# A change to a kernel

A Trainium2 kernel in raw Bass. Each change is traced through the code before it is run; then its result is given, and at the end why.

## The inputs

From the reference program:

~~~python
kernel_name = 'mk_macaron_d1_jaxref_r4_58db85'
~~~

The reference program's inputs, by name, type and shape:

~~~text
L0_attn_hidden_states: float32 [2, 1024, 512]
L0_attn_W_in: float32 [8512, 512]
L0_attn_conv_w: float32 [4352, 1, 4]
L0_attn_conv_b: float32 [4352]
L0_attn_dt_bias: float32 [64]
L0_attn_A_log: float32 [64]
L0_attn_D_param: float32 [64]
L0_attn_norm_w: float32 [4096]
L0_attn_W_out: float32 [512, 4096]
L0_ffn_router_w: float32 [8, 512]
L0_ffn_wg: float32 [8, 512, 256]
L0_ffn_wu: float32 [8, 512, 256]
L0_ffn_wd: float32 [8, 256, 512]
L0_ffn_sg_w: float32 [512, 256]
L0_ffn_sg_b: float32 [256]
L0_ffn_su_w: float32 [512, 256]
L0_ffn_su_b: float32 [256]
L0_ffn_sd_w: float32 [256, 512]
L0_ffn_sd_b: float32 [512]
~~~

## The kernel

This version passes the check below. Parts that the changes do not touch are left out, as marked.

~~~python
from contextlib import ExitStack
import concourse.bass as bass
from concourse import mybir
F32 = mybir.dt.float32
F32R = mybir.dt.float32r
BF16 = mybir.dt.bfloat16
I32 = mybir.dt.int32
ALU = mybir.AluOpType
ACT = mybir.ActivationFunctionType
AX = mybir.AxisListType
P = 128
D = 512
KT = D // P
BLK = 512
TPB = BLK // P
LN_EPS = 1e-5
class Sems:
    def __init__(self, nc, ctx, phase):
        self.nc, self.ctx, self.phase = nc, ctx, phase
    def __call__(self, name):
        return self.ctx.enter_context(self.nc.semaphore(f"{self.phase}_{name}"))
# ... lines 22 to 31 left out
def link(eng, sem, base=0):
    n = [0]
    def done(ins):
        n[0] += 1
        ins.then_inc(sem, 1)
        eng.wait_ge(sem, base + n[0])
    return done
class LayerNorm:
    def __init__(self, nc, ctx, sem, tiles, x_tile, xt_hi, xt_lo, ident, psum, xn=None):
        self.tiles, self.blocks = tiles, tiles // TPB
        self.x_tile, self.xt_hi, self.xt_lo, self.ident, self.psum = x_tile, xt_hi, xt_lo, ident, psum
        def sb(name, shape):
            return ctx.enter_context(nc.sbuf_tensor(f"{sem.phase}_{name}", shape, F32))
# ... lines 45 to 54 left out
    def stats(self, eng, call, b, loaded=None):
# ... lines 56 to 67 left out
    def root(self, eng, call, b):
        s = slice(b * TPB, b * TPB + TPB)
        eng.wait_ge(self.s_var, call * self.blocks + b + 1)
        eng.activation(self.roots[:, s], self.var[:, s], ACT.Sqrt).then_inc(self.s_root, 1)
    def normalise(self, eng, call, b):
        self.scale(eng, call, b)
        for t in range(b * TPB, b * TPB + TPB):
            self.rows(eng, call, t)
            if t > b * TPB:
                self.low(eng, call, t - 1)
        self.low(eng, call, b * TPB + TPB - 1)
    def scale(self, eng, call, b):
        s = slice(b * TPB, b * TPB + TPB)
        eng.wait_ge(self.s_root, call * self.blocks + b + 1)
        refine_rsqrt(eng, link(eng, self.s_chain, (call * self.blocks + b) * 5), self.rstd[:, s],
                     self.roots[:, s], self.var[:, s], self.tmp[:, s])
    def rows(self, eng, call, t):
        if t >= 2:
            eng.wait_ge(self.s_tr, call * self.tiles + t - 1)
        eng.tensor_scalar(self.xn[:, t % 2, :], self.x_tile(t), self.moments[:, t, 0:1],
                          self.rstd[:, t:t + 1], ALU.subtract, ALU.mult).then_inc(self.s_xn, 1)
    def low(self, eng, call, t):
        eng.wait_ge(self.s_hi, call * self.tiles + t + 1)
        c = slice(t * P, t * P + P)
        eng.tensor_tensor(self.xt_lo[:, :, c], self.psum(t), self.xt_hi[:, :, c].bitcast(F32),
                          ALU.subtract).then_inc(self.s_lo, 1)
    def high(self, eng, call, tiles):
        for t in tiles:
            eng.wait_ge(self.s_tr, call * self.tiles + t + 1)
            eng.activation(self.xt_hi[:, :, t * P:(t + 1) * P], self.psum(t), ACT.Copy).then_inc(self.s_hi, 1)
    def transposes(self, eng, call, tiles):
        T = self.tiles
        for t in tiles:
            eng.wait_ge(self.s_xn, call * T + t + 1)
            if t >= 2:
                eng.wait_ge(self.s_lo, call * T + t - 1)
            for k in range(KT):
                last = eng.transpose(self.psum(t)[:, k, :], self.xn[:, t % 2, k * P:(k + 1) * P],
                                     self.ident)
            last.then_inc(self.s_tr, 1)
# ... lines 108 to 118 left out
def ffn_phase(nc, phase, x, hidden, w, out, slots_in, slots_out, sem):
    E, _, I = w["wg"].shape
    IT = I // P
    T = x.shape[1]
    NB = T // TPB
# ... lines 124 to 132 left out
    XS, YS, GROUP, GROUPS = 3, 2, 4, 4
    BIG = 3.0e38
    ctx = ExitStack()
    with ctx:
        own = Sems(nc, ctx, phase)
        def sb(name, shape, dt=F32):
            return ctx.enter_context(nc.sbuf_tensor(f"{phase}_{name}", shape, dt))
        def ps(name, shape):
            return ctx.enter_context(nc.psum_tensor(f"{phase}_{name}", shape, F32))
# ... lines 142 to 151 left out
        ident = sb("ident", [P, P])
        one, pause = sb("one", [P, 1]), sb("pause", [P, 1])
# ... lines 154 to 161 left out
        var, root, rstd, tmp, shift = (sb(n, [P, T]) for n in ("var", "root", "rstd", "tmp", "shift"))
# ... lines 163 to 167 left out
        best, first, weight = sb("best", [P, 2, T]), sb("first", [P, 2, T]), sb("weight", [P, 2, T])
# ... lines 169 to 197 left out
        s_low, s_rank, s_both, s_counted, s_route, s_tab = (sem("low"), sem("rank"), sem("both"), sem("counted"),
                                                            sem("route"), sem("tab"))
        s_scat = own("scat")
        s_xs = [sem(f"xs{i}") for i in range(XS)]
# ... lines 202 to 402 left out
            def rows(t):
                if t % TPB == 0:
                    act.wait_ge(s_chain, 6 * (t // TPB + 1))
                act.activation(xn[:, t, :], x[:, t, :], ACT.Identity, bias=shift[:, t:t + 1],
                               scale=rstd[:, t:t + 1]).then_inc(s_xn, 1)
# ... lines 408 to 498 left out
            def stats(b):
                if hidden is not None:
                    dve.wait_ge(s_x[b], 16)
                n = b * 2 * TPB
                for t in range(TPB):
                    dve.bn_stats(stat[:, t, :], x[:, b * TPB + t, :]).then_inc(s_stat, 1)
                for t in range(TPB):
                    dve.wait_ge(s_stat, n + t + 1)
                    dve.bn_aggr(moments[:, b * TPB + t, :], stat[:, t, :]).then_inc(s_stat, 1)
                dve.wait_ge(s_stat, n + 2 * TPB)
                s = slice(b * TPB, (b + 1) * TPB)
                dve.tensor_scalar(var[:, s], moments[:, s, 1], LN_EPS, None, ALU.add).then_inc(s_var, 1)
            def scale(b):
                s = slice(b * TPB, (b + 1) * TPB)
                dve.wait_ge(s_root, b + 1)
                refine_rsqrt(dve, link(dve, s_chain, b * 6), rstd[:, s], root[:, s], var[:, s], tmp[:, s])
                dve.scalar_tensor_tensor(shift[:, s], moments[:, s, 0], -1.0, rstd[:, s], ALU.mult,
                                         ALU.mult).then_inc(s_chain, 1)
# ... lines 517 to 549 left out
            def accumulate(g):
                t = tile_of(g)
                dve.wait_ge(s_dn, g + 1)
                if g >= LAST:
                    dve.wait_ge(s_comb, t + 1 if summed_first(t) else T + t + 1)
                dve.scalar_tensor_tensor(x[:, t, :], p_dn[:, g % 2, :], 0.5, x[:, t, :], ALU.mult,
                                         ALU.add).then_inc(s_acc, 1)
# ... lines 557 to 707 left out
        def _(pe):
# ... lines 709 to 715 left out
            def score(q):
                pe.wait_ge(s_xllo, (q + 1) * TPB)
                if q >= 2:
                    pe.wait_ge(s_logrow, q - 1)
                for k in range(KT):
                    for j, a in enumerate((in_lo, in_hi)):
                        mm = pe.matmul(p_gu[0:2 * E, q % 2, :], router_hl[:, k, :], a[:, 2 + q % 2, k, :],
                                       start=(k == 0 and j == 0), stop=(k == KT - 1 and j == 1))
                mm.then_inc(s_lg, 1)
# ... lines 725 to 780 left out
            def outer(g):
# ... lines 782 to 803 left out
                for k in range(IT):
# ... lines 805 to 807 left out
                    mm = pe.matmul(bank, hl, whi[:, k, :], start=False, stop=(k == IT - 1))
# ... lines 809 to 849 left out
def mamba_phase(nc, phase, x, batches, w, spent):
    DI, _ = w["out_t"].shape
    HEADS = w["dt_bias"].shape[0]
    HD = DI // HEADS
    N = P
    T = x.shape[1] // batches
    NB = T // TPB
    CT = 2
    GC = CT * P
    GH = GC // HD
    G = DI // GC
    CPB = TPB
    UNITS = G * NB
    TAPS = w["conv_w"].shape[2]
    HALO = TAPS - 1
# ... lines 865 to 869 left out
    with ctx:
        sem = Sems(nc, ctx, phase)
        def sb(name, shape, dt=F32):
            return ctx.enter_context(nc.sbuf_tensor(f"{phase}_{name}", shape, dt))
        def ps(name, shape):
            return ctx.enter_context(nc.psum_tensor(f"{phase}_{name}", shape, F32))
        ident = sb("ident", [P, P])
        causal = sb("causal", [P, P])
        ones = sb("ones", [P, 2])
        one = sb("one", [P, 1])
# ... lines 880 to 883 left out
        dt_bias, decay_rate = sb("dt_bias", [P, HEADS]), sb("decay_rate", [P, HEADS])
# ... lines 885 to 889 left out
        bc = sb("bc", [P, 2, T * P])
        b_rows = sb("b_rows", [P, T, N])
# ... lines 892 to 894 left out
        to_end = sb("to_end", [P, T, HEADS])
        exp_last = sb("exp_last", [P, T, HEADS])
        square_sum = sb("square_sum", [P, T * P])
        total = sb("total", [P, T, D])
        var, root, rstd, tmp = (sb(n, [P, T]) for n in ("var", "root", "rstd", "tmp"))
# ... lines 900 to 905 left out
        xdt = sb("xdt", [P, CPB, GH, HD])
        xend = sb("xend", [P, CPB, GH, HD])
        mix = sb("mix", [P, 2, GH, P])
        carry = sb("carry", [P, 2, CT, P])
        rise = sb("rise", [P, 2, CT, 2 * P])
        g_hi, g_lo = sb("g_hi", [P, CT, BLK], F32R), sb("g_lo", [P, CT, BLK], F32R)
        soft_t, soft_m = sb("soft_t", [HEADS, T * P]), sb("soft_m", [P, T * HEADS])
        exp_t = xdt[0:HEADS, :, :, :].rearrange("p c h d -> p (c h d)")
# ... lines 914 to 919 stand in the diff
        norm_rows = staged[0:DI // P, P * TAPS + P:P * TAPS + 2 * P]
        skip_all = total[:, 2, 0:HEADS]
        p_proj = ps("p_proj", [P, CT, BLK])
        p_tr, p_st = ps("p_tr", [P, BLK]), ps("p_st", [P, BLK])
        p_y = ps("p_y", [P, 2, 2, CT, P])
        p_out = ps("p_out", [P, 2, D])
        p_var = p_out[:, 0, 0:2 * T]
        p_taps = p_out[:, 0, 0:TAPS * CONV_TILES].rearrange("p (k j) -> p j k", k=TAPS)
        p_bias = p_out[:, 0, TAPS * CONV_TILES:(TAPS + 1) * CONV_TILES]
        p_norm = p_out[:, 0, (TAPS + 1) * CONV_TILES:(TAPS + 1) * CONV_TILES + DI // P]
        p_y_flat, p_y_next = (p_y[:, i, :, :, :].rearrange("p a h d -> p (a h d)") for i in range(2))
        p_dt_t = (p_tr[0:HEADS, :], p_y_next[0:HEADS, :])
        s_const, s_small, s_rate = sem("const"), sem("small"), sem("rate")
        s_turned, s_vec = sem("turned"), sem("vec")
# ... lines 934 to 936 left out
        s_dt, s_arg, s_u, s_soft, s_cum, s_cumc = (sem("dt"), sem("arg"), sem("u"), sem("soft"), sem("cum"),
                                                   sem("cumc"))
        s_last, s_clamp, s_exps, s_cumt, s_cumtc = (sem("last"), sem("clamp"), sem("exps"), sem("cumt"),
                                                    sem("cumtc"))
        s_brow, s_browc, s_score, s_clear = sem("brow"), sem("browc"), sem("score"), sem("clear")
        s_px, s_pz, s_xtr, s_y2, s_st, s_pout = (
            sem("px"), sem("pz"), sem("xtr"), sem("y2"), sem("st"), sem("pout"))
        s_xraw, s_xs, s_zs, s_exp, s_ghi, s_sq = (sem("xraw"), sem("xs"), sem("zs"), sem("exp"),
                                                  sem("ghi"), sem("sq"))
        s_conv, s_sum, s_g, s_glo, s_xdt, s_mix = (sem("conv"), sem("sum"), sem("g"), sem("glo"),
# ... lines 947 to 952 left out
        s_stored, s_cuml = sem("stored"), [sem(f"cuml{j}") for j in range(2)]
        s_rise = [sem(f"rise{j}") for j in range(2)]
        cum_rows, exp_rows = (nc.dram_tensor(f"{phase}_{n}_rows", [batches, HEADS, T * P], F32).ap()
                              for n in ("cum", "exp"))
        s_var, s_vara, s_root, s_fin, s_add = (sem("var"), sem("vara"), sem("root"), sem("fin"),
                                               sem("add"))
        lns = LayerNorm(nc, ctx, sem, T, None, xt_hi, xt_lo, ident[:, :], None, xn=xs[:, 0, :, :])
        def layer_norm_of(k):
            lns.x_tile = lambda t: x[:, k * T + t, :]
            banks = (p_y_flat, p_st[:, :]) if k == 0 else (p_proj[:, 0, :], p_proj[:, 1, :])
            lns.psum = lambda t: banks[t % 2].rearrange("p (k c) -> p k c", k=KT)
        CLEARS = 1 + CPB
        CONVS = UNITS + NB
# ... lines 966 to 973 stand in the diff
            return gi * PAIR + (k * (G + 1) + 1) * PAIR
        def conv_end(k, gi, b, ct):
            return conv_base(k, gi) + ((ct + 1) * HALO if b == 0 else CT * HALO + (ct + 1) * 2 * HALO)
        def unit(k, gi, b):
            u = gi * NB + b
            return u + k * UNITS, u + NB + k * CONVS
        block = ctx.enter_context(nc.Block())
        @block.sync
        def _(sp):
# ... lines 983 to 995 left out
            def load_cum(k, gi, u, j, first=False):
                if not first:
                    sp.wait_ge(s_exp, gi * (NB * CPB) + ((k * UNITS + u - 1) * CPB + 2 * j + 2))
                at = u % NB * BLK + j * 2 * P
                rows = cum_rows[k, bass.ds(gi * GH + u // NB * GH, GH), at:at + 2 * P]
                sp.dma_start(cum_l[:, j, :, :], rows.partition_broadcast(P)).then_inc(s_cuml[j], 16)
            def load_rise(k, gi, u, j, first=False):
                if not first:
                    sp.wait_ge(s_car, gi * (NB * CPB) + ((k * UNITS + u - 1) * CPB + 2 * j + 2))
                at = u % NB * BLK + j * 2 * P
                rows = exp_rows[k, bass.ds(gi * GH + u // NB * GH, GH), at:at + 2 * P]
# ... lines 1007 to 1010 left out
            for k in range(batches):
                sx, sz = k * (G + 1), k * (4 * G + 2)
                if k == 0:
                    load_in(sx, B0, sz, DT0, HEADS)
                    for rows, src in ((tap_rows, w["conv_w"].rearrange("(j p) a k -> j (p a k)", p=P)),
                                      (bias_rows, w["conv_b"].rearrange("(j p) -> j p", p=P)),
                                      (norm_rows, w["norm_w"].rearrange("(j p) -> j p", p=P)),
                                      (skip_all, w["D_param"].partition_broadcast(P)),
                                      (dt_bias[:, :], w["dt_bias"].partition_broadcast(P)),
                                      (decay_rate[:, :], w["A_log"].partition_broadcast(P))):
                        sp.dma_start(rows, src).then_inc(s_small, 16)
                load_in(sx + 1, X0, sz + 2, Z0)
# ... lines 1023 to 1033 stand in the diff
                with sp.Fori(1, G) as gi:
                    load_in(gi + (sx + 1), gi * GC + X0, gi * 4 + (sz + 2), gi * GC + Z0)
                    load_cum(k, gi, -1, 1)
                    load_rise(k, gi, -1, 0)
                    load_cum(k, gi, 0, 0)
                    load_rise(k, gi, -1, 1)
                    load_cum(k, gi, 0, 1)
# ... lines 1041 to 1050 left out
        def _(pool):
# ... lines 1052 to 1057 left out
            pool.memset(one[:, :], 1.0).then_inc(s_const, 1)
            pool.wait_ge(s_const, 6)
            def low(hi, lo, raw, rounded, n, done):
                pool.wait_ge(rounded, n)
                pool.tensor_tensor(lo, raw, hi.bitcast(F32), ALU.subtract).then_inc(done, 2)
# ... lines 1063 to 1089 left out
            def decay_x(k, gi, b, j, first=False):
                U, V = unit(k, gi, b)
# ... lines 1092 to 1103 left out
            def slot(k, gi, b, first=False, second=False, last=False, group0=False, last_group=False):
                U, V = unit(k, gi, b)
# ... lines 1106 to 1192 left out
        def _(act):
            def first_tap(k, gi, b, ct, dst, tile, first=False):
# ... lines 1195 to 1200 left out
                act.activation(dst, p_proj[:, ct, :], ACT.Identity, bias=conv_bias[:, bass.ds(tile, 1)],
                               scale=taps[:, bass.ds(tile, 1), HALO]).then_inc(s_xraw, 1)
            def tap_x(k, gi, b, ct, young=False):
                U, V = unit(k, gi, b)
                if not young:
                    act.wait_ge(s_g, U * CT - CT)
                first_tap(k, gi, b, ct, xs[:, b, ct, :], gi * CT + ct)
            def tap_bc(k, b, ct):
                first_tap(k, -1, b, ct, bc[:, ct, b * BLK:(b + 1) * BLK], DI // P + ct, first=k == 0)
# ... lines 1210 to 1212 left out
            def silu_z(U, parity, ct, young=False):
                act.wait_ge(s_pz, U * CT + ct + 1)
                if not young:
                    act.wait_ge(s_sqs, U * CT - 2 * CT + ct + 1)
                act.activation(zs[:, parity, ct, :], p_proj[:, ct, :], ACT.Silu).then_inc(s_zs, 1)
            def rms_root(k):
                act.wait_ge(s_vara, k + 1)
                act.activation(root[:, :], var[:, :], ACT.Sqrt).then_inc(s_root, 1)
            def high(U, gi, b, ct, second=False):
                act.wait_ge(s_g, U * CT + ct + 1)
                if not second:
                    act.wait_ge(s_pout, U * TPB)
                act.activation(g_hi[:, ct, :], zs[:, b, ct, :], ACT.Copy,
                               scale=norm_w[:, bass.ds(gi * CT + ct, 1)]).then_inc(s_ghi, 1)
# ... lines 1227 to 1257 left out
            def dt_copy(k, b):
                act.wait_ge(s_dtt, k * NB + b + 1)
                act.activation(dt_t[:, b * BLK:(b + 1) * BLK], p_dt_t[b], ACT.Copy).then_inc(s_dtt_copy, 1)
            def first_round(k, bc=False, z=False, x=False):
                n = (k * (G + 1) + 1) * 16
                if bc:
                    if k > 0:
                        act.wait_ge(s_pz, k * UNITS * CT)
                        act.wait_ge(s_px, k * CONVS * CT)
                    act.wait_ge(s_raw_z, n)
                    act.activation(in_hi[:, CT, :, 0:HEADS], raw_z[:, :, 0:HEADS], ACT.Copy).then_inc(s_round_first, 1)
                    act.wait_ge(s_raw_x, n)
                    for ct in range(CT):
                        act.activation(in_hi[:, ct, :, :], raw_x[:, :, ct * P:(ct + 1) * P],
                                       ACT.Copy).then_inc(s_round_first, 1)
                if z:
                    act.wait_ge(s_dtt, (k + 1) * NB)
                    act.wait_ge(s_raw_z, n + 16)
                    for ct in range(CT):
                        act.activation(in_hi[:, CT + ct, :, :], raw_z[:, :, ct * P:(ct + 1) * P],
                                       ACT.Copy).then_inc(s_round_first, 1)
                if x:
                    act.wait_ge(s_raw_x, n + 16)
                    for ct in range(CT):
                        act.wait_ge(s_px, (k * CONVS + NB - 1) * CT + ct + 1)
                        act.activation(in_hi[:, ct, :, :], raw_x[:, :, ct * P:(ct + 1) * P],
                                       ACT.Copy).then_inc(s_round_first, 1)
            def slot(k, gi, b, first=False, second=False, last=False, last_group=False):
                U, V = unit(k, gi, b)
                gn, bn = (gi, 1) if b == 0 else (gi + 1, 0)
                gp = gi if b == 1 else gi - 1
                more = last and k + 1 < batches
# ... lines 1290 to 1304 left out
                elif not last_group:
                    round_x(k, gi, V, 0)
                if not last:
                    tap_x(k, gn, bn, 1, first)
                exponents(k, gi, b, 3)
                if more:
# ... lines 1311 to 1320 stand in the diff
                if not last:
                    for ct in range(CT):
                        silu_x(k, gn, bn, ct)
                    silu_z(U + 1, 1 - b, 0, first)
                    if b == 0 and not last_group:
                        round_x(k, gi, V, 1)
                    silu_z(U + 1, 1 - b, 1, first)
# ... lines 1328 to 1332 left out
            def vectors():
                act.wait_ge(s_turned, 1)
                act.activation(taps[:, :, :], p_taps, ACT.Copy).then_inc(s_vec, 1)
                act.activation(conv_bias[:, :], p_bias, ACT.Copy).then_inc(s_vec, 1)
                act.activation(norm_w[:, :], p_norm, ACT.Copy).then_inc(s_vec, 1)
                act.wait_ge(s_small, SMALL)
                per = P // HD
                for a in range(per):
                    act.activation(skip[a * HD:(a + 1) * HD, :],
                                   skip_all[a * HD:(a + 1) * HD, :].rearrange("p (j a) -> p j a", a=per)[:, :, a],
                                   ACT.Copy).then_inc(s_vec, 1)
# ... lines 1344 to 1405 stand in the diff
                    slot(k, gi, 0)
                    slot(k, gi, 1)
                slot(k, G - 1, 0, last_group=True)
                slot(k, G - 1, 1, last=True)
            for ct in range(CT):
                high(batches * UNITS - 1, G - 1, NB - 1, ct)
# ... lines 1412 to 1415 left out
        def _(dve):
            def conv_step(k, gi, b, ct, tile, dst, i):
                U, V = unit(k, gi, b)
# ... lines 1419 to 1422 left out
                if i == 1:
                    dve.wait_ge(s_xraw, V * CT + ct + 1)
                else:
                    dve.wait_ge(s_conv, n + per * (i - 2) + 1)
                dve.scalar_tensor_tensor(dst[:, i:BLK], p_proj[:, ct, 0:BLK - i], tap[:, 0, j:j + 1], dst[:, i:BLK],
                                         ALU.mult, ALU.add).then_inc(s_conv, 1)
                if b == 1:
                    if i > 1:
                        dve.wait_ge(s_conv, n + per * (i - 1))
                    dve.scalar_tensor_tensor(dst[:, 0:i], halo[:, ct, HALO - i:HALO], tap[:, 0, j:j + 1], dst[:, 0:i],
                                             ALU.mult, ALU.add).then_inc(s_conv, 1)
            def conv_x(k, gi, b, ct, steps):
                for i in steps:
                    conv_step(k, gi, b, ct, gi * CT + ct, xs[:, b, ct, :], i)
            def gate(k, gi, b):
                U, V = unit(k, gi, b)
                dve.wait_ge(s_sum, U * CPB + CPB)
# ... lines 1440 to 1447 left out
            def accumulate(U, b, t):
                dve.wait_ge(s_pout, U * TPB + t + 1)
                tile = b * TPB + t
                dve.tensor_tensor(total[:, tile, :], p_out[:, t % 2, :], total[:, tile, :],
                                  ALU.add).then_inc(s_acc, 1)
            def stage(k, gi, first=False):
                heads = bass.ds(gi * GH, GH)
                U, _ = unit(k, gi, 0)
                if not first:
                    dve.wait_ge(s_exp, U * CPB)
# ... lines 1458 to 1464 left out
            def times_dt(k, gi, b, j, first=False):
                U, V = unit(k, gi, b)
                heads = bass.ds(gi * GH, GH)
                dve.wait_ge(s_xtr, U * 2 + j + 1)
                if not first:
                    dve.wait_ge(s_y2, U * CPB - CPB + 2 * j + 2)
                    dve.wait_ge(s_xend, U * 2 - 2 + j + 1)
                c = b * CPB + 2 * j
                dve.tensor_tensor(xdt[:, 2 * j:2 * j + 2, :, :],
                                  p_tr[:, :].rearrange("p (c h d) -> p c h d", c=2, h=GH),
                                  dt[:, c:c + 2, heads].unsqueeze(3).broadcast_to([P, 2, GH, HD]),
                                  ALU.mult).then_inc(s_xdt, 1)
            def slot(k, gi, b, first=False, second=False, last=False, group0=False, nearly=False):
                U, V = unit(k, gi, b)
                more = last and k + 1 < batches
# ... lines 1480 to 1482 left out
                def combine(c):
# ... lines 1484 to 1494 left out
                    for ct in range(CT):
                        done = dve.scalar_tensor_tensor(xs[:, b, ct, cols], xs[:, b, ct, cols],
# ... lines 1497 to 1555 left out
                if not last:
                    if b == 1:
                        stage(k, gn)
                    times_dt(k, gn, bn, 0)
                add_carry(3)
                if more:
                    gate(k, gi, b)
# ... lines 1563 to 1572 stand in the diff
                dve.wait_ge(s_var, k + 1)
                dve.tensor_scalar(var[:, :], p_var.rearrange("p (t a) -> p t a", a=2)[:, :, 0],
                                  1.0 / DI, RMS_EPS, ALU.mult, ALU.add).then_inc(s_vara, 1)
            def last_rstd(k):
                dve.wait_ge(s_root, k + 1)
                refine_rsqrt(dve, link(dve, s_fin, k * FIN_STEPS), rstd[:, :], root[:, :], var[:, :], tmp[:, :])
            def finish(k, tiles):
                for t in tiles:
# ... lines 1581 to 1592 stand in the diff
                V0 = k * CONVS
                def conv_bc(b, ct, i):
# ... lines 1595 to 1664 stand in the diff
                with dve.Fori(1, G - 1) as gi:
                    slot(k, gi, 0)
                    slot(k, gi, 1)
                slot(k, G - 1, 0, nearly=True)
                slot(k, G - 1, 1, last=True)
            gate(batches - 1, G - 1, NB - 1)
            gate_low(batches * UNITS - 1, G - 1, NB - 1)
# ... lines 1672 to 1677 left out
        def _(pe):
# ... lines 1679 to 1686 left out
            def project_x(k, gi, b, ct, first=False):
                U, V = unit(k, gi, b)
                if first:
                    pe.wait_ge(s_conv, conv_end(k, -1, 1, ct))
                else:
                    pe.wait_ge(s_zs, U * CT - CT + ct + 1)
                if b == 0:
                    pe.wait_ge(s_split_x, (gi + (k * (G + 1) + 1)) * 4 + 2 * ct + 2)
                project(p_proj[:, ct, :], ct, b).then_inc(s_px, 1)
            def project_z(k, gi, b, ct):
                U, V = unit(k, gi, b)
                pe.wait_ge(s_conv, conv_end(k, gi, b, ct))
                if b == 0:
                    pe.wait_ge(s_split_z, gi * 4 + (k * (4 * G + 2) + 2 * ct + 4))
                project(p_proj[:, ct, :], CT + ct, b).then_inc(s_pz, 1)
            def project_out(k, gi, b, tiles, young=False):
                U, _ = unit(k, gi, b)
                for t in tiles:
# ... lines 1705 to 1710 left out
                    c = slice(t * P, (t + 1) * P)
                    for ct in range(CT):
                        pe.matmul(p_out[:, t % 2, :], g_hi[:, ct, c], out_lo[:, ct, :], start=(ct == 0), stop=False)
                        pe.matmul(p_out[:, t % 2, :], g_hi[:, ct, c], out_hi[:, ct, :], start=False, stop=False)
                        last = pe.matmul(p_out[:, t % 2, :], g_lo[:, ct, c], out_hi[:, ct, :], start=False,
                                         stop=(ct == CT - 1))
                    last.then_inc(s_pout, 1)
# ... lines 1718 to 1724 stand in the diff
                    for ct in range(CT):
                        s = (2 * j + c) * P
                        mm = pe.transpose(p_tr[:, c * GC + ct * P:c * GC + (ct + 1) * P],
                                          xs[:, b, ct, s:s + P], ident[:, :])
                mm.then_inc(s_xtr, 1)
            def dt_columns(k, b):
                pe.wait_ge(lns.s_lo, k * T + (b + 1) * TPB)
                if b == 0:
                    pe.wait_ge(s_split_z, k * (4 * G + 2) + 2)
                elif k > 0:
                    pe.wait_ge(s_y, k * UNITS * CPB)
                c = slice(b * BLK, (b + 1) * BLK)
                for kk in range(KT):
                    for j, (a, ww) in enumerate([(xt_lo, in_hi), (xt_hi, in_lo), (xt_hi, in_hi)]):
                        mm = pe.matmul(p_dt_t[b], ww[:, CT, kk, 0:HEADS], a[:, kk, c],
                                       start=(kk == 0 and j == 0), stop=(kk == KT - 1 and j == 2))
                mm.then_inc(s_dtt, 1)
            def slot(k, gi, b, first=False, second=False, last=False):
                U, V = unit(k, gi, b)
                gn, bn = (gi, 1) if b == 0 else (gi + 1, 0)
                gp, bp = (gi, 0) if b == 1 else (gi - 1, 1)
                def recur(c):
                    s = (b * CPB + c) * P
                    if not (first and c < 2):
                        pe.wait_ge(s_y, U * CPB + c - 1)
                    if not (first and c == 0):
                        pe.wait_ge(s_state, U * CPB + c)
                    pe.wait_ge(s_mix, U * CPB + c + 1)
# ... lines 1753 to 1757 left out
                    for h in range(GH):
                        rows_of = slice(h % 2 * HD, (h % 2 + 1) * HD)
                        mm = pe.matmul(p_y[rows_of, c % 2, 0, h // 2, :], xdt[:, c, h, :], mix[:, c % 2, h, :],
                                       start=True, stop=True)
                    mm.then_inc(s_y2, 1)
# ... lines 1763 to 1803 left out
            def mean_square(k):
                pe.wait_ge(s_sqs, (k + 1) * UNITS * CT)
                pe.wait_ge(s_acc, (k + 1) * UNITS * TPB)
                for t in range(T):
                    mm = pe.matmul(p_var[:, 2 * t:2 * t + 2], square_sum[:, t * P:(t + 1) * P], ones[:, :],
                                   start=True, stop=True)
                mm.then_inc(s_var, 1)
            pe.wait_ge(s_const, 6)
            for k in range(batches):
                V0 = k * CONVS
                def project_bc(b, ct):
                    if b == 0:
                        pe.wait_ge(s_split_x, k * (G + 1) * 4 + 2 * ct + 2)
                    else:
                        pe.wait_ge(s_conv, conv_end(k, -1, 0, ct))
                    project(p_proj[:, ct, :], ct, b).then_inc(s_px, 1)
                if k == 0:
                    layer_norm_of(0)
                    lns.transposes(pe, k, range(TPB))
                    pe.wait_ge(s_small, SMALL)
                    for i in range(TAPS):
                        pe.transpose(p_taps[:, :, i], tap_rows.rearrange("j (p k) -> j p k", k=TAPS)[:, :, i],
                                     ident[0:CONV_TILES, 0:CONV_TILES])
# ... lines 1827 to 1884 stand in the diff
                    slot(k, gi, 0)
                    slot(k, gi, 1)
                slot(k, G - 1, 0)
                slot(k, G - 1, 1, last=True)
            project_out(batches - 1, G - 1, NB - 1, range(TPB))
            mean_square(batches - 1)
def macaron_block(nc, hidden, ffn, mamba, out):
    batches, length, _ = hidden.shape
    tiles = batches * length // P
# ... lines 1894 to 1926 left out
~~~

## The check

Each version is built for the chip and then run in the instruction-level simulator with its race detector on. The run must end, and the outputs must be finite and agree with the reference within bounds. A version can fail by a data race, a semaphore race, a deadlock, NaN or inf, wrong values, a read of memory that it has not written, or a refusal by the build. The simulator fills memory that was never written with NaN and refuses most reads of bytes that still belong to an earlier tile.

## Change 1, to the kernel above

~~~diff
--- before.py
+++ after.py
@@ -914,6 +914,7 @@
         cum_t = mix[0:HEADS, :, :, :].rearrange("p a h l -> p (a h l)")
         work = [scores[:, 0:T // 2, :].rearrange("p t l -> p (t l)"), b_rows[:, 0:T // 2, :].rearrange("p t n -> p (t n)"),
                 soft_m[:, :]]
+        spare = soft_m[:, 0:1]
         dt_t = soft_t[:, :]
         staged = total[0:CONV_TILES, 0:2, :].rearrange("p t d -> p (t d)")
         tap_rows, bias_rows = staged[:, 0:P * TAPS], staged[:, P * TAPS:P * TAPS + P]
@@ -966,8 +967,11 @@
         PAIR = 3 * CT * HALO
         SMALL = 16 * 6
         VECTORS = 3 + P // HD
-        SERIES = (13, 11, 9, 7, 5, 3)
-        SOFT_STEPS = 8 + len(SERIES)
+        LOG1P = (-0.0033184648491442204, 0.02020455151796341, -0.057664383202791214, 0.10680549591779709,
+                 -0.15355393290519714, 0.19695399701595306, -0.24958586692810059, 0.33330512046813965,
+                 -0.4999993145465851, 1.0)
+        ARG_STEPS = 3
+        SOFT_STEPS = len(LOG1P) + 2
         FIN_STEPS = 5
         ROUNDS = 1 + 3 * CT
         def conv_base(k, gi):
@@ -1023,11 +1027,12 @@
                 load_out(k * G, 0)
                 sp.wait_ge(s_cumtc, k * 4 + 2)
                 sp.dma_start(cum_rows[k], cum_t).then_inc(s_stored, 16)
+                sp.wait_ge(s_stored, k * 32 + 16)
+                for j in range(2):
+                    load_cum(k, 0, 0, j, first=True)
                 sp.wait_ge(s_cumtc, k * 4 + 4)
                 sp.dma_start(exp_rows[k], exp_t).then_inc(s_stored, 16)
                 sp.wait_ge(s_stored, (k + 1) * 32)
-                for j in range(2):
-                    load_cum(k, 0, 0, j, first=True)
                 for j in range(2):
                     load_rise(k, 0, 0, j, first=True)
                 load_cum(k, 0, 1, 0)
@@ -1311,10 +1316,10 @@
                     first_round(k + 1, bc=True)
                     layer_norm_of(k + 1)
                     lns.high(act, k + 1, range(T - 2))
+                    dt_copy(k + 1, 0)
+                    lns.high(act, k + 1, range(T - 2, T))
                     for ct in range(CT):
                         high(U, gi, b, ct)
-                    dt_copy(k + 1, 0)
-                    lns.high(act, k + 1, range(T - 2, T))
                     dt_copy(k + 1, 1)
                     for ct in range(CT):
                         square(U, b, ct)
@@ -1344,62 +1349,66 @@
                 act.wait_ge(s_vec, VECTORS)
             for k in range(batches):
                 V0 = k * CONVS
+                def silu_bc(b, ct):
+                    act.wait_ge(s_conv, conv_end(k, -1, b, ct))
+                    c = slice(b * BLK, (b + 1) * BLK)
+                    act.activation(bc[:, ct, c], bc[:, ct, c], ACT.Silu).then_inc(s_xs, 1)
+                def rows_of_b(j):
+                    act.wait_ge(s_brow, k * 2 + j + 1)
+                    act.activation(b_rows[:, 4 * j:4 * j + 4, :],
+                                   (p_y_flat, p_st[:, :])[j].rearrange("p (t n) -> p t n", t=4),
+                                   ACT.Copy).then_inc(s_browc, 1)
                 if k == 0:
                     layer_norm_of(0)
-                    for b in range(NB):
-                        lns.root(act, k, b)
+                    lns.root(act, k, 0)
                     first_round(0, bc=True)
-                    lns.high(act, k, range(TPB))
+                    lns.high(act, k, range(1))
+                    lns.root(act, k, 1)
+                    lns.high(act, k, range(1, TPB + 2))
                     dt_copy(0, 0)
-                    lns.high(act, k, range(TPB, TPB + 2))
                     vectors()
-                    tap_bc(k, 0, 0)
                     lns.high(act, k, range(TPB + 2, T))
                     dt_copy(0, 1)
-                else:
-                    tap_bc(k, 0, 0)
+                    act.activation(decay_rate[:, :], decay_rate[:, :], ACT.Exp).then_inc(s_rate, 1)
+                act.wait_ge(s_arg, k * ARG_STEPS + 2)
+                act.activation(work[0], work[1], ACT.Exp).then_inc(s_u, 1)
+                tap_bc(k, 0, 0)
                 first_round(k, z=True)
                 tap_bc(k, 0, 1)
-                if k == 0:
-                    act.activation(decay_rate[:, :], decay_rate[:, :], ACT.Exp).then_inc(s_rate, 1)
-                act.wait_ge(s_arg, (k + 1) * 4)
-                act.activation(work[0], work[1], ACT.Exp).then_inc(s_u, 1)
                 for ct in range(CT):
                     tap_bc(k, 1, ct)
                 first_round(k, x=True)
                 U0, V_first = unit(k, 0, 0)
-                for ct in range(CT):
-                    tap_x(k, 0, 0, ct, k == 0)
-                for b in range(NB):
-                    for ct in range(CT):
-                        act.wait_ge(s_conv, conv_end(k, -1, b, ct))
-                        c = slice(b * BLK, (b + 1) * BLK)
-                        act.activation(bc[:, ct, c], bc[:, ct, c], ACT.Silu).then_inc(s_xs, 1)
-                act.wait_ge(s_cumc, k + 1)
-                act.wait_ge(s_last, k + 1)
-                act.activation(exp_last[:, :, :], p_st[:, :].rearrange("p (t h) -> p t h", t=T),
-                               ACT.Exp).then_inc(s_exps, 1)
-                act.wait_ge(s_clamp, (k + 1) * 2)
-                act.activation(to_end[:, :, :], to_end[:, :, :], ACT.Exp).then_inc(s_exps, 1)
+                silu_bc(0, 0)
+                silu_bc(0, 1)
+                rows_of_b(0)
+                silu_bc(1, 0)
+                tap_x(k, 0, 0, 0, k == 0)
+                rows_of_b(1)
+                if k > 0:
+                    rms_root(k - 1)
+                act.wait_ge(s_soft, (k + 1) * SOFT_STEPS)
+                act.activation(spare, one[:, :], ACT.Exp)
                 for j, bank in enumerate((p_tr[0:HEADS, :], p_y_next[0:HEADS, :])):
                     act.wait_ge(s_cumt, k * 2 + j + 1)
                     act.activation(cum_t[:, j * BLK:(j + 1) * BLK], bank, ACT.Copy).then_inc(s_cumtc, 1)
                 for j, bank in enumerate((p_tr[0:HEADS, :], p_y_next[0:HEADS, :])):
                     act.activation(exp_t[:, j * BLK:(j + 1) * BLK], bank, ACT.Exp).then_inc(s_cumtc, 1)
-                for j in range(2):
-                    act.wait_ge(s_brow, k * 2 + j + 1)
-                    act.activation(b_rows[:, 4 * j:4 * j + 4, :],
-                                   (p_y_flat, p_st[:, :])[j].rearrange("p (t n) -> p t n", t=4),
-                                   ACT.Copy).then_inc(s_browc, 1)
-                if k > 0:
-                    rms_root(k - 1)
+                act.wait_ge(s_clamp, k * 2 + 1)
+                act.activation(exp_last[:, :, :], p_st[:, :].rearrange("p (t h) -> p t h", t=T),
+                               ACT.Exp).then_inc(s_exps, 1)
+                act.wait_ge(s_clamp, (k + 1) * 2)
+                act.activation(to_end[:, :, :], to_end[:, :, :], ACT.Exp).then_inc(s_exps, 1)
+                tap_x(k, 0, 0, 1, k == 0)
                 for ct in range(CT):
                     silu_x(k, 0, 0, ct)
-                for ct in range(CT):
-                    silu_z(U0, 0, ct, True)
-                act.wait_ge(s_stored, (k + 1) * 32)
+                silu_z(U0, 0, 0, True)
+                silu_bc(1, 1)
+                act.activation(spare, one[:, :], ACT.Exp)
+                act.wait_ge(s_stored, k * 32 + 16)
                 for c in range(2):
                     exponents(k, 0, 0, c, young=True)
+                silu_z(U0, 0, 1, True)
                 slot(k, 0, 0, first=True)
                 slot(k, 0, 1, second=True)
                 with act.Fori(1, G - 1) as gi:
@@ -1563,10 +1572,10 @@
                 next_rows(6, 7)
                 for t in range(2 if last else 0, CPB):
                     add_out(t)
+                    if more:
+                        lns.low(dve, k + 1, T - CPB + t)
                 if more:
                     gate_low(U, gi, b)
-                    for t in range(T - 2, T):
-                        lns.low(dve, k + 1, t)
                 if not last:
                     times_dt(k, gn, bn, 1)
             def mean_square(k):
@@ -1581,12 +1590,20 @@
                     dve.scalar_tensor_tensor(x[:, k * T + t, :], total[:, t, :], rstd[:, t:t + 1],
                                              x[:, k * T + t, :], ALU.mult, ALU.add).then_inc(s_add, 1)
             layer_norm_of(0)
-            for b in range(NB):
-                lns.stats(dve, 0, b)
+            lns.stats(dve, 0, 0)
             for k in range(batches):
                 if k == 0:
-                    for b in range(NB):
-                        lns.normalise(dve, k, b)
+                    lns.scale(dve, 0, 0)
+                    lns.rows(dve, 0, 0)
+                    lns.rows(dve, 0, 1)
+                    lns.stats(dve, 0, 1)
+                    for t in range(2, T):
+                        lns.low(dve, 0, t - 2)
+                        if t == TPB:
+                            lns.scale(dve, 0, 1)
+                        lns.rows(dve, 0, t)
+                    for t in range(T - 2, T):
+                        lns.low(dve, 0, t)
                     dve.wait_ge(s_small, SMALL)
                     dve.wait_ge(s_vec, VECTORS)
                     dve.wait_ge(s_const, 6)
@@ -1595,70 +1612,77 @@
                     conv_step(k, -1, b, ct, DI // P + ct, bc[:, ct, b * BLK:(b + 1) * BLK], i)
                 v = dt[:, :, :]
                 u, a, m = (x_.rearrange("p (t h) -> p t h", t=T) for x_ in work)
-                step = link(dve, s_arg, k * 4)
+                step = link(dve, s_arg, k * ARG_STEPS)
                 dve.wait_ge(s_dt, k + 1)
                 step(dve.tensor_tensor(v, p_y_flat.rearrange("p (t h) -> p t h", t=T),
                                        dt_bias[:, :].unsqueeze(1).broadcast_to([P, T, HEADS]), ALU.add))
-                step(dve.tensor_scalar(a, v, -1.0, None, ALU.mult))
-                step(dve.tensor_tensor(a, a, v, ALU.min))
+                step(dve.scalar_tensor_tensor(a, v, -1.0, v, ALU.mult, ALU.min))
                 step(dve.tensor_scalar(m, v, 0.0, None, ALU.max))
-                for ct in range(CT):
+                r, soft = v, k * SOFT_STEPS
+                def log1p(*powers):
+                    for n in powers:
+                        if n == 0:
+                            dve.wait_ge(s_u, k + 1)
+                            dve.tensor_scalar(r, u, LOG1P[0], None, ALU.mult).then_inc(s_soft, 1)
+                        else:
+                            dve.wait_ge(s_soft, soft + n)
+                            dve.scalar_tensor_tensor(r, r, LOG1P[n], u, ALU.add, ALU.mult).then_inc(s_soft, 1)
+                def last_out(*tiles):
                     if k > 0:
-                        for t in range(2):
-                            accumulate(k * UNITS - 1, NB - 1, 2 * ct + t)
-                    for i in range(1, TAPS):
-                        conv_bc(0, ct, i)
-                dve.wait_ge(s_u, k + 1)
-                step = link(dve, s_soft, k * SOFT_STEPS)
-                q, r = a, v
-                step(dve.tensor_scalar(r, u, 2.0, None, ALU.add))
-                step(dve.reciprocal(r, r))
-                step(dve.tensor_tensor(u, u, r, ALU.mult))
-                step(dve.tensor_tensor(q, u, u, ALU.mult))
-                step(dve.tensor_scalar(r, q, 1.0 / 15, None, ALU.mult))
-                for n, c in enumerate(SERIES):
-                    if n > 0:
-                        dve.wait_ge(s_soft, k * SOFT_STEPS + 5 + n)
-                    dve.scalar_tensor_tensor(r, r, 1.0 / c, q, ALU.add, ALU.mult).then_inc(s_soft, 1)
-                    if n < CT * HALO:
-                        conv_bc(1, n // HALO, n % HALO + 1)
-                soft = k * SOFT_STEPS + 5 + len(SERIES)
-                dve.wait_ge(s_soft, soft)
-                step = link(dve, s_soft, soft)
-                step(dve.scalar_tensor_tensor(r, r, 1.0, u, ALU.add, ALU.mult))
-                step(dve.scalar_tensor_tensor(v, r, 2.0, m, ALU.mult, ALU.add))
+                        for t in tiles:
+                            accumulate(k * UNITS - 1, NB - 1, t)
+                last_out(0)
+                log1p(0, 1, 2)
+                for i in range(1, TAPS):
+                    conv_bc(0, 0, i)
+                log1p(3)
+                for i in range(1, TAPS):
+                    conv_bc(0, 1, i)
+                last_out(1)
+                log1p(4, 5)
+                last_out(2)
+                for i in range(1, TAPS):
+                    conv_bc(1, 0, i)
+                    log1p(5 + i)
+                last_out(3)
+                log1p(9)
+                dve.wait_ge(s_soft, soft + len(LOG1P))
+                step = link(dve, s_soft, soft + len(LOG1P))
+                step(dve.tensor_tensor(v, r, m, ALU.add))
                 dve.wait_ge(s_rate, 1)
                 step(dve.scalar_tensor_tensor(u, v, -1.0, decay_rate[:, :].unsqueeze(1).broadcast_to([P, T, HEADS]),
                                               ALU.mult, ALU.mult))
-                conv_x(k, 0, 0, 0, (1,))
+                conv_bc(1, 1, 1)
                 if k > 0:
                     mean_square(k - 1)
                 dve.wait_ge(s_cum, k + 1)
                 dve.tensor_copy(cum[:, :, :], p_y_flat.rearrange("p (t h) -> p t h", t=T)).then_inc(s_cumc, 1)
-                conv_x(k, 0, 0, 0, (2,))
-                conv_x(k, 0, 0, 0, (3,))
+                conv_bc(1, 1, 2)
+                conv_bc(1, 1, 3)
                 dve.wait_ge(s_last, k + 1)
                 step = link(dve, s_clamp, k * 2)
-                dve.wait_ge(s_exps, k * 2 + 1)
                 step(dve.tensor_tensor(to_end[:, :, :], p_st[:, :].rearrange("p (t h) -> p t h", t=T),
                                        cum[:, :, :], ALU.subtract))
                 step(dve.tensor_scalar(to_end[:, :, :], to_end[:, :, :], 0.0, None, ALU.min))
-                for j in range(2):
+                def mask(j):
                     dve.wait_ge(s_score, k * 2 + j + 1)
                     dve.tensor_tensor(scores[:, 4 * j:4 * j + 4, :], p_out[:, j, :].rearrange("p (t l) -> p t l", t=4),
                                       causal[:, :].unsqueeze(1).broadcast_to([P, 4, P]),
                                       ALU.mult)
+                conv_x(k, 0, 0, 0, range(1, TAPS))
+                mask(0)
                 conv_x(k, 0, 0, 1, range(1, TAPS))
                 dve.wait_ge(s_exps, k * 2 + 2)
                 stage(k, 0, first=True)
+                dve.wait_ge(s_stored, (k + 1) * 32)
+                times_dt(k, 0, 0, 0, first=True)
                 if k > 0:
                     last_rstd(k - 1)
-                    finish(k - 1, range(2))
-                dve.wait_ge(s_stored, (k + 1) * 32)
-                times_dt(k, 0, 0, 0, first=True)
+                    finish(k - 1, range(1))
                 times_dt(k, 0, 0, 1, first=True)
+                mask(1)
                 if k > 0:
-                    finish(k - 1, range(2, 6))
+                    finish(k - 1, range(1, 6))
                 slot(k, 0, 0, first=True, group0=True)
                 dve.wait_ge(s_clear, (k + 1) * CLEARS)
                 slot(k, 0, 1, second=True)
@@ -1718,7 +1742,7 @@
             def rows(k, gi, b, j, first=False):
                 U, V = unit(k, gi, b)
                 if j == 0:
-                    pe.wait_ge(s_xs, V * CT + CT)
+                    pe.wait_ge(s_xs, V * CT + CT - first)
                 if not (first and j == 0):
                     pe.wait_ge(s_xdt, U * 2 + j)
                 for c in range(2):
@@ -1827,58 +1851,67 @@
                     pe.transpose(p_bias, bias_rows, ident[0:CONV_TILES, 0:CONV_TILES])
                     pe.transpose(p_norm, norm_rows, ident[0:DI // P, 0:DI // P]).then_inc(s_turned, 1)
                     dt_columns(0, 0)
-                    lns.transposes(pe, k, range(TPB, TPB + 2))
-                    project_bc(0, 0)
-                    lns.transposes(pe, k, range(TPB + 2, T))
+                    lns.transposes(pe, k, range(TPB, T))
                 dt_columns(k, 1)
-                if k > 0:
-                    project_out(k - 1, G - 1, NB - 1, (0,))
+                def last_out(*tiles):
+                    if k > 0:
+                        project_out(k - 1, G - 1, NB - 1, tiles)
+                def turn_b(j):
+                    pe.wait_ge(s_arg, k * ARG_STEPS + 1)
+                    pe.wait_ge(s_xs, V0 * CT + 2 * j + 1)
+                    bank = (p_y_flat, p_st[:, :])[j]
+                    for t in range(4):
+                        s = (4 * j + t) * P
+                        mm = pe.transpose(bank[:, t * P:(t + 1) * P], bc[:, 0, s:s + P], ident[:, :])
+                    mm.then_inc(s_brow, 1)
+                def score(j):
+                    pe.wait_ge(s_xs, V0 * CT + 2 if j == 0 else (V0 + NB + 1) * CT)
+                    if k > 0:
+                        pe.wait_ge(s_vara, k)
+                    for t in range(4):
+                        s = (4 * j + t) * P
+                        mm = pe.matmul(p_out[:, j, t * P:(t + 1) * P], bc[:, 0, s:s + P], bc[:, 1, s:s + P],
+                                       start=True, stop=True)
+                    mm.then_inc(s_score, 1)
+                last_out(0)
                 pe.wait_ge(s_dtt_copy, (k + 1) * NB)
                 for t in range(T):
                     mm = pe.transpose(p_y_flat[:, t * HEADS:(t + 1) * HEADS], dt_t[:, t * P:(t + 1) * P],
                                       ident[0:HEADS, 0:HEADS])
                 mm.then_inc(s_dt, 1)
-                if k > 0:
-                    project_out(k - 1, G - 1, NB - 1, (1,))
-                    project_bc(0, 0)
+                project_bc(0, 0)
                 project_bc(0, 1)
-                if k > 0:
-                    project_out(k - 1, G - 1, NB - 1, (2, 3))
-                for ct in range(CT):
-                    project_bc(1, ct)
+                last_out(1, 2)
+                project_bc(1, 0)
+                last_out(3)
+                project_bc(1, 1)
                 if k > 0:
                     mean_square(k - 1)
-                for ct in range(CT):
-                    project_x(k, 0, 0, ct, first=True)
-                pe.wait_ge(s_soft, k * SOFT_STEPS + SOFT_STEPS)
+                turn_b(0)
+                project_x(k, 0, 0, 0, first=True)
+                turn_b(1)
+                pe.wait_ge(s_soft, (k + 1) * SOFT_STEPS)
+                pe.wait_ge(s_browc, k * 2 + 1)
                 pe.matmul(p_y_flat, causal[:, :], work[0], start=True, stop=True).then_inc(s_cum, 1)
+                pe.wait_ge(s_vec, VECTORS)
+                score(0)
                 pe.wait_ge(s_cumc, k + 1)
+                pe.wait_ge(s_browc, k * 2 + 2)
                 pe.matmul(p_st[:, :], ident[:, P - 1:P].broadcast_to([P, P]), cum[:, :, :].rearrange("p t h -> p (t h)"),
                           start=True, stop=True).then_inc(s_last, 1)
                 for j, bank in enumerate((p_tr[0:HEADS, :], p_y_next[0:HEADS, :])):
                     for t in range(4):
                         mm = pe.transpose(bank[:, t * P:(t + 1) * P], cum[:, 4 * j + t, :], ident[:, :])
                     mm.then_inc(s_cumt, 1)
-                pe.wait_ge(s_vec, VECTORS)
-                pe.wait_ge(s_xs, (V0 + NB) * CT)
-                pe.wait_ge(s_clamp, (k + 1) * 2)
-                for j in range(2):
-                    bank = (p_y_flat, p_st[:, :])[j]
-                    for t in range(4):
-                        s = (4 * j + t) * P
-                        mm = pe.transpose(bank[:, t * P:(t + 1) * P], bc[:, 0, s:s + P], ident[:, :])
-                    mm.then_inc(s_brow, 1)
-                for j in range(2):
-                    for t in range(4):
-                        s = (4 * j + t) * P
-                        mm = pe.matmul(p_out[:, j, t * P:(t + 1) * P], bc[:, 0, s:s + P], bc[:, 1, s:s + P],
-                                       start=True, stop=True)
-                    mm.then_inc(s_score, 1)
-                for ct in range(CT):
-                    project_z(k, 0, 0, ct)
-                pe.wait_ge(s_browc, (k + 1) * 2)
-                for j in range(2):
-                    rows(k, 0, 0, j, first=True)
+                project_x(k, 0, 0, 1, first=True)
+                project_z(k, 0, 0, 0)
+                pe.wait_ge(s_cumtc, (k + 1) * 4)
+                pe.wait_ge(s_exps, k * 2 + 1)
+                pe.wait_ge(s_clamp, k * 2 + 1)
+                rows(k, 0, 0, 0, first=True)
+                project_z(k, 0, 0, 1)
+                rows(k, 0, 0, 1, first=True)
+                score(1)
                 slot(k, 0, 0, first=True)
                 slot(k, 0, 1, second=k == 0)
                 with pe.Fori(1, G - 1) as gi:
~~~

### Trace

1. Hunks in order.
- `spare = soft_m[:, 0:1]` is an alias.
- Constants: `LOG1P` has 10 terms, `ARG_STEPS` = 3, `SOFT_STEPS` = 12.
- SP: the first `load_cum` moves ahead of the exp store.
- ACT last slot: `dt_copy(k+1,0)` and `lns.high` move ahead of `high`.
- ACT head: new order of `silu_bc`, `rows_of_b`, `tap_x`, `exp_last`, and two dummy Exp writes to `spare`.
- DVE last slot: `lns.low` is interleaved with `add_out`.
- DVE head: split layer norm, Horner series, reordered `conv_bc`, accumulates, masks and finish.
- PE: `s_xs` threshold minus `first`; `turn_b`, `score`, `project_x` and `project_z` reordered over p_y_flat, p_st, p_out, p_tr, p_proj.

2. Do the counts close? `log1p(0)` gives soft+1, and power n waits `soft + n`. The calls 0,1,2 / 3 / 4,5 / 6,7,8 / 9 cover all ten, reaching soft+10. The link adds two, reaching 12 = `SOFT_STEPS`. `s_arg` gets three steps per batch (add, min, max); ACT waits for k*3+2, where `a` is complete.

3. Is the arithmetic right? `(v * -1.0) min v` is -|v|. Horner ends with `(r + 1.0) * u`, the step before adds -0.5, and the ten coefficients sum to about 0.693147 = ln 2 at u = 1. Then v = r + m. Softplus holds.

4. Aliases. `r` is `v`, last read as input by the max step; the link waits for that before `log1p(0)` overwrites it. `u` is scores tiles 0..3, and `mask(0)` overwrites them only after DVE's `s_cum` wait, so PE has read them. `a` is b_rows tiles 0..3; the only reader is the ACT Exp, and `rows_of_b(0)` waits for `s_brow`, which PE raises only after an `s_xs` increment that ACT makes after the Exp. `spare` lands on `m`: the first dummy waits for `s_soft` 12, past the add that reads `m`. The next batch's `m` write follows `s_dt`, which needs an ACT `dt_copy` issued after both dummies. `one` is ready, because DVE waited for `s_const` 6 before any softplus step.

5. SP. `wait_ge(s_stored, k*32+16)` comes before the exp store is issued, so only the cum store can meet it. Could `load_cum` overwrite cum_l still in use? Its release semaphore is `s_exp` from ACT; the cum store needs `s_cumtc` k*4+2, which ACT increments after every old exponent. ACT's weaker stored wait protects `mix` (cum_t); `xdt` (exp_t) is protected by DVE's `s_stored (k+1)*32` before `times_dt`.

6. Layer norm, k = 0. DVE: scale 0, rows 0, rows 1, stats 1, then low(0), rows 2. ACT: root 0, high 0, root 1 (needs stats 1, not blocked), high 1..5. At t=4 DVE does low(2), scale(1), rows(4). PE reaches dt_columns(0,0) once low(3) is done, at t=5; rows(4) and rows(5) do not need it (rows(5) needs transpose 3). Transposes 4..7 follow, releasing high 4 and 5, and dt_copy blocks nothing earlier. No cycle.

7. `s_xs` in ACT order: bc(0,0)=1, bc(0,1)=2, bc(1,0)=3, silu_x 4 and 5, bc(1,1)=6. `turn_b(0)` waits for 1, `turn_b(1)` for 3, `score(0)` for 2, `rows(...first)` for 2*2+2-1=5, `score(1)` for (0+2+1)*2=6. Each threshold means exactly the tiles that it reads.

8. Convolution order stays (0,0),(0,1),(1,0),(1,1),x0,x1, so the running `s_conv` totals are 3,6,12,18,21,24. `project_x(0)` waits for 12 and `project_x(1)` for 18, matching `conv_end`. ACT's `tap_x` 0 precedes `tap_x` 1, and PE's `s_px` order agrees.

9. PSUM. p_y_flat: `turn_b(0)` follows `s_arg` k*3+1 (DVE read done), and the cum matmul follows `s_browc` k*2+1. p_st: `turn_b(1)` follows the old readers through `s_xs`/`s_arg`; the last-row matmul follows `s_browc` k*2+2. DVE subtracts first, then ACT reads after `s_clamp` k*2+1. That replaces the removed `s_exps` wait, so the two engines do not meet in one bank. p_tr and p_y_next: `rows` is behind `s_cumtc (k+1)*4`. p_st's next writer is behind `s_exps` and `s_clamp`. p_out bank 0: `score(0)` waits for `s_vec`, and for `s_vara` k when k>0; `s_vara` also follows the accumulate of tile 3 in bank 1.

10. Deadlock, k > 0? PE: out 0, dt transposes, bc(0,0), bc(0,1), out 1,2, bc(1,0), out 3, bc(1,1). DVE: acc 0, conv(0,0), conv(0,1), acc 1, acc 2, conv(1,0), acc 3. Tile 2 needs acc 0; tile 3 needs acc 1, whose convolutions need only projections issued earlier. `mean_square` then needs acc 3, which needs conv(1,0), already projected.

11. Later: ACT's `rows_of_b(1)` needs `turn_b(1)`, which needs bc(1,0) and the first projected x; both are earlier. `rms_root` needs DVE's mean square, which does not need ACT's later work. `mask(1)` needs `score(1)`, which follows `rows(1)`, which needs `times_dt(0)`, which DVE issued before the mask.

12. Last slot with `more`: t = 2,3 gives low(T-2), low(T-1), the same tiles as before. They wait for ACT's `lns.high`, now ahead of `high`. That needs PE's transposes 6 and 7 and dt_columns(k+1,0), inside left-out PE lines. Their printed waits need at most the fifth or sixth low, and nothing from `gate_low`. The exact order there is not shown.

13. Is `mask(1)` late for its reader? It covers score tiles 4..7, used by b=1. ACT's b=1 `silu_x` waits for convolutions that DVE issues in slot(0,0), after the mask. The consumer line itself is left out. The late `silu_bc(1,1)` has readers in the second half of bc; on PE `score(1)` waits for its count before slot(0,0). Readers of bc on other engines, if any, are left out.

14. Weighing: no printed line shows a fault. The riskiest new access is PE's early use of p_st between `turn_b(1)` and the last-row matmul, closed by `pe.wait_ge(s_browc, k * 2 + 2)`; next is the late bc(1,1), closed on PE by the `s_xs` value 6. The forecast is that the version passes, with doubt left for hidden consumers.

Verdict before the run: it passes the check (chance of passing: 76 in 100).

### Result

The version passed the check. It also gave the right result on a Trainium2 chip.

## Why change 1 passed

A near version failed with a data race:

~~~text
PsumBankConflict: PSUM bank conflict (core 0): Activation READ(mamba_p_st) and the earlier DVE READ(mamba_p_st) both use PSUM bank 3, partitions 0-31, and nothing orders them: the earlier instruction is DVE instruction #452 and engine Activation is only synchronized with DVE instructions through #447.
Prior Instruction I-10896 : DVE TensorTensor wait:S[mamba_last]>=1 out=[dt.float32@mamba_to_end_set:[[512, 128], [1, 512]]] in=[dt.float32@mamba_p_st_set:[[512, 128], [1, 512]], dt.float32@mamba_cum_set:[[512, 128], [1, 512]]] op=AluOpType.subtract  update:S[mamba_clamp]++1
[cut]
~~~

From that version to this one:

~~~diff
--- before.py
+++ after.py
@@ -1395,5 +1395,5 @@
                 for j, bank in enumerate((p_tr[0:HEADS, :], p_y_next[0:HEADS, :])):
                     act.activation(exp_t[:, j * BLK:(j + 1) * BLK], bank, ACT.Exp).then_inc(s_cumtc, 1)
-                act.wait_ge(s_last, k + 1)
+                act.wait_ge(s_clamp, k * 2 + 1)
                 act.activation(exp_last[:, :, :], p_st[:, :].rearrange("p (t h) -> p t h", t=T),
                                ACT.Exp).then_inc(s_exps, 1)
~~~

The easiest place to break is `p_st`, which two engines read after PE's `s_last` matmul: DVE subtracts `cum` from it into `to_end`, and ACT takes its Exp into `exp_last`. The change removes DVE's `dve.wait_ge(s_exps, k * 2 + 1)`, which had put DVE's read after ACT's. The order is now reversed and kept by ACT's `act.wait_ge(s_clamp, k * 2 + 1)`: the first `s_clamp` increment comes from DVE's subtract itself, the only one of the two clamp steps that reads `p_st`.

The near version had `act.wait_ge(s_last, k + 1)` there. Both readers then waited only for PE's matmul. Its message names exactly this pair: ACT READ and DVE READ of `mamba_p_st`, bank 3, the DVE TensorTensor subtract with `S[mamba_clamp]++1`, DVE instruction #452 against synchronization only through #447.

The deciding rule comes from the message, and the Trainium skill's page on PSUM agrees: two different engines must not access one bank and quadrant together, reads against reads included.

PE waits for both `s_exps` and `s_clamp` at `k * 2 + 1` before its first `rows`, which writes `p_tr`; no printed line writes `p_st` between the `s_last` matmul and those waits, and its next writer is in left-out lines. The earlier reuse of the bank is held by `pe.wait_ge(s_browc, k * 2 + 2)`, after ACT has copied the turned B rows out. The polynomial covers u = exp(-|v|), at most 1.

The trace in hindsight. The forecast was right. Step 9 decided it: it saw that `s_clamp` "replaces the removed s_exps wait", which is the protection the near version lacked. The closing step ranked the bank's earlier handover, behind `s_browc`, as riskiest instead of this read pair, but both were closed. The recounts hold: `SOFT_STEPS` 12, `s_xs` thresholds 1, 3, 2, 5 and 6, convolution totals 3 to 24. Steps 12 and 13 rested on left-out lines, as they said: the PE order in the last slot and the consumers of `scores` and `bc`. Step 7's counts 4 and 5 and step 10's wait of tiles 2 and 3 on earlier accumulates also rest on left-out bodies. The pass shows no fault there in the simulator, and the chip run gave the right result.

To carry over. When a change removes a wait between two engines that read the same PSUM bank, check that something still orders one reader after the other, such as a wait for an increment made by the other reader's own instruction; both waiting only on the producer leaves read against read unordered.
